# Batched node transposes and node products at the head of the graph convolution phase, with separate weight semaphores and a new PSUM bank plan

A Trainium2 kernel in raw Bass, reviewed for correctness before it was run.

## The reference

~~~python
import numpy as np
import jax
import jax.numpy as jnp
def _softmax(x, axis=-1):
    return jax.nn.softmax(x, axis=axis)
def _gelu(x):
    return jax.nn.gelu(x, approximate=True)
def _silu(x):
    return jax.nn.silu(x)
def _sigmoid(x):
    return jax.nn.sigmoid(x)
def _layernorm(x, axis=-1, eps=1e-05):
    m = jnp.mean(x, axis=axis, keepdims=True)
    v = jnp.var(x, axis=axis, keepdims=True)
    return (x - m) / jnp.sqrt(v + eps)
def _scatter_add(tgt, idx, src, axis=0):
    return tgt.at[idx].add(src)
def _segment_sum(src, seg, n):
    return jax.ops.segment_sum(src, seg, n)
kernel_name = 'mk_gnn_resnorm_d2_gnn_r32_57d555'
def setup_inputs(seed: int=0):
    np.random.seed(seed)
    _w = jnp.asarray
    def _rec_inputs():
        import jax
        import jax.numpy as jnp
        _gk = jax.random.key(seed)
        x = -0.0001006 + 1 * jax.random.normal(jax.random.fold_in(_gk, 1), (3125, 96), jnp.float32)
        _s = jax.random.randint(jax.random.fold_in(_gk, 2), (50000,), 0, 3125, jnp.int32)
        _d = jax.random.randint(jax.random.fold_in(_gk, 3), (50000,), 0, 3125, jnp.int32)
        _loop = jnp.arange(3125, dtype=jnp.int32)
        src = jnp.concatenate([_s, _d, _loop])
        dst = jnp.concatenate([_d, _s, _loop])
        _o = jnp.argsort(dst, stable=True)
        src = src[_o]
        dst = dst[_o]
        edge_attr_32 = 0.000196303 + 1.00016 * jax.random.normal(jax.random.fold_in(_gk, 12), (103125, 32), jnp.float32)
        edge_weight = jax.random.uniform(jax.random.fold_in(_gk, 14), (103125,), jnp.float32, 0.0, 1)
        return (x, src, dst, edge_attr_32, edge_weight)
    x, src, dst, edge_attr_32, edge_weight = _rec_inputs()
    def _L0_gnn_setup():
        import jax, jax.numpy as jnp
        import numpy as np
        N_NODES = 50000
        N_EDGES = 25000
        EMB = 96
        LAYER_NUM = 3
        key = jax.random.key(seed)
        k1, k2, k3, k4 = jax.random.split(key, 4)
        X = jax.random.normal(k1, (N_NODES, EMB), dtype=jnp.float32)
        vals = jax.random.uniform(k2, (N_EDGES,), dtype=jnp.float32)
        rows = jax.random.randint(k3, (N_EDGES,), 0, N_NODES, dtype=jnp.int64)
        cols = jax.random.randint(k4, (N_EDGES,), 0, N_NODES, dtype=jnp.int64)
        return {'X': X, 'vals': vals, 'rows': rows, 'cols': cols}
    _L0_gnn_all = _L0_gnn_setup()
    _L0_gnn_in = {k: v for k, v in _L0_gnn_all.items() if k in ()}
    del _L0_gnn_all
    def _L1_gnn_setup():
        import jax, jax.numpy as jnp
        import numpy as np
        N, E = (50000, 25000)
        DIN = DOUT = 96
        DE = 32
        def _egnn_conv(x, src, dst, edge_attr, W_msg, W_edge, W_root, b):
            msg = x[src] @ W_msg + edge_attr @ W_edge
            agg = jax.ops.segment_max(msg, dst, num_segments=x.shape[0])
            agg = jnp.where(jnp.isneginf(agg), 0.0, agg)
            return agg + x @ W_root + b
        key = jax.random.key(seed)
        ks = jax.random.split(key, 10)
        rn = lambda k, sh, sc: jax.random.normal(k, sh, jnp.float32) * sc
        return {'X': rn(ks[0], (N, DIN), 1.0), 'edge_index': jax.random.randint(ks[1], (2, E), 0, N, jnp.int32), 'edge_attr': rn(ks[2], (E, DE), 1.0), 'W1_msg': rn(ks[3], (DIN, DOUT), DIN ** (-0.5)), 'W1_edge': rn(ks[4], (DE, DOUT), DE ** (-0.5)), 'W1_root': rn(ks[5], (DIN, DOUT), DIN ** (-0.5)), 'b1': jnp.zeros((DOUT,), jnp.float32), 'W2_msg': rn(ks[6], (DOUT, DOUT), DOUT ** (-0.5)), 'W2_edge': rn(ks[7], (DE, DOUT), DE ** (-0.5)), 'W2_root': rn(ks[8], (DOUT, DOUT), DOUT ** (-0.5)), 'b2': jnp.zeros((DOUT,), jnp.float32)}
    _L1_gnn_all = _L1_gnn_setup()
    _L1_gnn_in = {k: v for k, v in _L1_gnn_all.items() if k in ('W1_msg', 'W1_edge', 'W1_root', 'b1', 'W2_msg', 'W2_edge', 'W2_root', 'b2')}
    del _L1_gnn_all
    return {'x': x, 'src': src, 'dst': dst, 'edge_attr_32': edge_attr_32, 'edge_weight': edge_weight, 'L1_gnn_W1_msg': _L1_gnn_in['W1_msg'], 'L1_gnn_W1_edge': _L1_gnn_in['W1_edge'], 'L1_gnn_W1_root': _L1_gnn_in['W1_root'], 'L1_gnn_b1': _L1_gnn_in['b1'], 'L1_gnn_W2_msg': _L1_gnn_in['W2_msg'], 'L1_gnn_W2_edge': _L1_gnn_in['W2_edge'], 'L1_gnn_W2_root': _L1_gnn_in['W2_root'], 'L1_gnn_b2': _L1_gnn_in['b2']}
def reference(x, src, dst, edge_attr_32, edge_weight, L1_gnn_W1_msg, L1_gnn_W1_edge, L1_gnn_W1_root, L1_gnn_b1, L1_gnn_W2_msg, L1_gnn_W2_edge, L1_gnn_W2_root, L1_gnn_b2):
    import jax
    import jax.numpy as jnp
    def _L0_gnn_ref(X, vals, rows, cols):
        import jax, jax.numpy as jnp
        import numpy as np
        N_NODES = 50000
        N_EDGES = 25000
        EMB = 96
        LAYER_NUM = 3
        N = X.shape[0]
        ego = X
        acc = X
        for _ in range(LAYER_NUM):
            msgs = vals[:, None] * ego[cols]
            agg = jax.ops.segment_sum(msgs, rows, num_segments=N)
            ego = agg + agg * ego
            acc = acc + ego
        return acc / jnp.asarray(LAYER_NUM + 1, dtype=X.dtype)
    def _L1_gnn_ref(X, edge_index, edge_attr, W1_msg, W1_edge, W1_root, b1, W2_msg, W2_edge, W2_root, b2):
        import jax, jax.numpy as jnp
        import numpy as np
        N, E = (50000, 25000)
        DIN = DOUT = 96
        DE = 32
        def _egnn_conv(x, src, dst, edge_attr, W_msg, W_edge, W_root, b):
            msg = x[src] @ W_msg + edge_attr @ W_edge
            agg = jax.ops.segment_max(msg, dst, num_segments=x.shape[0])
            agg = jnp.where(jnp.isneginf(agg), 0.0, agg)
            return agg + x @ W_root + b
        src, dst = (edge_index[0], edge_index[1])
        c1 = jax.nn.leaky_relu(_egnn_conv(X, src, dst, edge_attr, W1_msg, W1_edge, W1_root, b1))
        c2 = jax.nn.leaky_relu(_egnn_conv(c1, src, dst, edge_attr, W2_msg, W2_edge, W2_root, b2))
        return c2
    edge_index = jnp.stack([src, dst])
    x = _layernorm(x + _L0_gnn_ref(x, edge_weight, src, dst), axis=-1)
    x = _layernorm(x + _L1_gnn_ref(x, edge_index, edge_attr_32, L1_gnn_W1_msg, L1_gnn_W1_edge, L1_gnn_W1_root, L1_gnn_b1, L1_gnn_W2_msg, L1_gnn_W2_edge, L1_gnn_W2_root, L1_gnn_b2), axis=-1)
    return x
_drawn_inputs = setup_inputs
def setup_inputs(seed=0):
    import zlib
    import numpy as np
    out = dict(_drawn_inputs(seed))
    spreads = {'L1_gnn_b1': (0.0, 0.271), 'L1_gnn_b2': (0.0, 0.287)}
    factors = {}
    for name, (base, spread) in spreads.items():
        noise = np.random.default_rng([zlib.crc32(name.encode()), seed]).standard_normal(out[name].shape)
        drawn = base * np.exp(spread * noise) if base else spread * noise
        out[name] = jnp.asarray(drawn.astype(out[name].dtype))
    for name, factor in factors.items():
        out[name] = (out[name] * factor).astype(out[name].dtype)
    return out
~~~

## The kernel before

This version passed the check below.

Parts that the change does not touch are left out, as marked.

~~~python
from contextlib import ExitStack
import concourse.bass as bass
from concourse import mybir
F32, BF16, I32 = mybir.dt.float32, mybir.dt.bfloat16, mybir.dt.int32
ALU, ACT, AX = mybir.AluOpType, mybir.ActivationFunctionType, mybir.AxisListType
P = 128
N, D, E, DE = 3125, 96, 103125, 32
ROUNDS = 3
EPS = 1e-5
SLOPE = 0.01
NB = 128
NA = -(-N // NB)
SPAD = NA * NB
NP = 125
NT = N // NP
G = NP // NA
NG = N // G
GT = NG // NP
GK = NP // G
CH = 512
NC = -(-E // CH)
ROW = 32
EW = 26 * ROW
EP = P * EW
PROWS = EP // ROW
WR = 8
WIN = WR * ROW
HALF = WIN // P
STEPS = GK * HALF
DPAD = N
SKIP = float(1 << 24)
FAR = -3.3e38
U = 4
PE_TILE = 3
PE_SLOTS = (1, 3)
NPE = sum(c % U in PE_SLOTS for c in range(NC))
PE_ROWS = EP // CH // U * len(PE_SLOTS)
# ... lines 38 to 48 left out
def persistent(nc, ctx, m):
    def sb(name, shape, dt=F32):
        return ctx.enter_context(nc.sbuf_tensor(name, shape, dt))
# ... lines 52 to 66 left out
    def dram(name, shape, dt=F32):
        return nc.dram_tensor(name, shape, dt, kind="Internal").ap()
# ... lines 69 to 80 left out
def load_source_order(nc, m, eng, sem, src, padded):
# ... lines 82 to 87 left out
    eng.dma_start(idx[0:rest // 4, full, :],
                  src[full * CH:E - rest % 4].rearrange("(p j) -> p j", j=4)).then_inc(sem, 16)
    eng.dma_start(idx[rest // 4:rest // 4 + 1, full, 0:rest % 4], src[E - rest % 4:E].unsqueeze(0)).then_inc(sem, 16)
    return 48
def phase_count(nc, m):
    with ExitStack() as ctx:
        def sb(name, shape, dt=F32):
            return ctx.enter_context(nc.sbuf_tensor(name, shape, dt))
        def sem(name):
            return ctx.enter_context(nc.semaphore(name))
# ... lines 98 to 102 left out
        HT = 16
# ... lines 104 to 112 left out
        hist = ctx.enter_context(nc.psum_tensor("hist", [NA, NB], F32))
        carry = ctx.enter_context(nc.psum_tensor("carry", [NA, 1], F32))
        bad = ctx.enter_context(nc.psum_tensor("bad", [1, 1], F32))
# ... lines 116 to 124 left out
        LOADS = 6
        @block.sync
        def _(sp):
            def load(buf, arr, sem):
                sp.dma_start(buf[0:full, :], arr[0:full * EW].rearrange("(p e) -> p e", e=EW)).then_inc(sem, 16)
                sp.dma_start(buf[full:full + 1, 0:rest], arr[full * EW:E].unsqueeze(0)).then_inc(sem, 16)
            sp.wait_ge(s_fill, 2)
            load(m.dst_sb, m.dst, s_dst)
# ... lines 133 to 137 left out
            load(m.w_sb, m.w, s_load)
            sp.dma_start(m.x[:, :, :], m.x_in.rearrange("(k p) d -> p k d", p=NP)).then_inc(s_load, 16)
            sp.dma_start(m.seg[NC * CH:NC * CH + 1, :], m.zero[0:1, :]).then_inc(s_load, 16)
            sp.wait_ge(s_ends, 1)
            sp.dma_start(m.ends[1:1 + SPAD].rearrange("(a b) -> a b", b=NB), ends_i[:, :]).then_inc(s_out, 16)
            sp.dma_start(m.ends[0:1].unsqueeze(0), first[:, :]).then_inc(s_out, 16)
            sp.wait_ge(s_out, 32)
            sp.wait_ge(s_load, 16 * LOADS)
        @block.gpsimd
        def _(g):
            nc.gpsimd.memset(m.src_idx[:, :], 0).then_inc(s_idx0, 1)
            nc.gpsimd.iota(m.ramp[:, :], pattern=[[1, P]], base=0, channel_multiplier=0).then_inc(s_ramp, 1)
            nc.gpsimd.memset(m.ident[:, :], 0.0).then_inc(s_gz, 1)
            nc.gpsimd.memset(tri[:, :], 1.0).then_inc(s_gz, 1)
            g.wait_ge(s_gz, 2)
# ... lines 153 to 165 left out
        def _(v):
# ... lines 167 to 196 left out
            link(nc.vector.tensor_copy(cnt[:, :], hist[:, :]))
            nc.vector.tensor_tensor_scan(run[:, :], cnt[:, :], zeros[:, :], 0.0, ALU.add, ALU.add).then_inc(s_tot, 1)
            v.wait_ge(s_carry, 1)
            nc.vector.tensor_scalar(ends_i[:, :], run[:, :], carry[:, 0:1], None, ALU.add).then_inc(s_ends, 1)
            v.wait_ge(s_bad, 1)
            link(nc.vector.tensor_copy(m.unsorted[:, :], bad[:, :]))
        @block.tensor
        def _(pe):
            pe.sem_inc(s_ohfree, 2)
            n_slots = EW // HT
            def count(k, slot, first, last):
                pe.wait_ge(s_oh, (slot + 1) * 2)
                for t in range(HT):
                    mm = nc.tensor.matmul(hist[:, :], oh_a[k][:, :, t], oh_b[k][:, :, t],
                                          start=first and t == 0, stop=last and t == HT - 1)
                mm.then_inc(s_ohfree, 1)
            count(0, 0, True, False)
            count(1, 1, False, False)
# ... lines 215 to 219 left out
            pe.wait_ge(s_drop, 1)
            nc.tensor.matmul(bad[:, :], drops[:, :], m.ones[:, :], start=True, stop=True).then_inc(s_bad, 1)
            pe.wait_ge(s_tot, 1)
            pe.wait_ge(s_const, 2)
            nc.tensor.matmul(carry[:, :], tri[:, :], run[:, NB - 1:NB], start=True, stop=True).then_inc(s_carry, 1)
def phase_sort(nc, m):
    with ExitStack() as ctx:
        def sb(name, shape, dt=F32):
            return ctx.enter_context(nc.sbuf_tensor(name, shape, dt))
        def sem(name):
            return ctx.enter_context(nc.semaphore(name))
# ... lines 231 to 245 left out
        across = ctx.enter_context(nc.psum_tensor("across", [P, P], F32))
# ... lines 247 to 252 left out
        PUTS = 4
# ... lines 254 to 313 left out
        def _(v):
            with v.If(v.value_load(m.unsorted[0:1, 0:1]) != 0):
                STEPS_V = 7
                def rank_batch(t, more):
# ... lines 318 to 338 left out
                    link(nc.vector.tensor_scalar(skip[:, :], skip[:, :], -1.0, SKIP, ALU.add, ALU.mult))
                    nc.vector.tensor_tensor(nkey[:, :], skip[:, :], wide[:, 0:1], ALU.add).then_inc(s_rank, 1)
                    assert count[0] == STEPS_V
                columns(v, rank_batch)
        @block.tensor
        def _(pe):
            with pe.If(pe.value_load(m.unsorted[0:1, 0:1]) != 0):
                def turn(t, more):
                    pe.wait_ge(s_wide, t + 1)
                    nc.tensor.transpose(across[:, :], wide[:, :], m.ident[:, :]).then_inc(s_acr, 1)
                columns(pe, turn)
def phase_pack(nc, m):
    with ExitStack() as ctx:
        def sb(name, shape, dt=F32):
            return ctx.enter_context(nc.sbuf_tensor(name, shape, dt))
        def sem(name):
            return ctx.enter_context(nc.semaphore(name))
# ... lines 356 to 361 left out
        ps_src = ctx.enter_context(nc.psum_tensor("ps_src", [PE_ROWS, P], F32))
# ... lines 363 to 376 left out
        def _(pe):
            pe.wait_ge(s_tsrc, 1)
            nc.tensor.transpose(ps_src[:, :], tile_src[:, :], m.ident[:, :]).then_inc(s_psrc, 1)
        @block.vector
        def _(v):
# ... lines 382 to 392 left out
            nc.vector.scalar_tensor_tensor(out=pack[:, :, 1], in0=dst[:, :], scalar=float(NA), in1=part[:, :],
                                           op0=ALU.mult, op1=ALU.add).then_inc(s_packed, 1)
            nc.vector.tensor_copy(pack[:, :, 2], m.w_sb[:, :]).then_inc(s_packed, 1)
            link(nc.vector.tensor_tensor(flag[:, 1:EW], dst[:, 1:EW], dst[:, 0:EW - 1], ALU.not_equal))
# ... lines 397 to 400 left out
def phase_adjacency(nc, m):
    BS = 10
    NBT = STEPS // BS
    BP = 7
    BANKS = [4] * 6 + [1]
    NBK = len(BANKS)
    CLOSES = [(HALF * sum(BANKS[:k + 1]) - 1) // BS for k in range(NBK)]
    LAG = 2
# ... lines 409 to 415 left out
    with ExitStack() as ctx:
        def sb(name, shape, dt=F32):
            return ctx.enter_context(nc.sbuf_tensor(name, shape, dt))
        def sem(name):
            return ctx.enter_context(nc.semaphore(name))
# ... lines 421 to 440 left out
        pt = [ctx.enter_context(nc.psum_tensor(f"pt{k}", [P, 512], F32)) for k in range(8)]
# ... lines 442 to 450 left out
        CUT = 112
# ... lines 452 to 583 left out
        def _(pe):
            pe.wait_ge(s_over, 1)
            nc.tensor.matmul(pt[6][0:1, 0:1], overs[:, :], m.ones[0:NP, :], start=True, stop=True).then_inc(s_crowd, 1)
            def turn_slots(w):
                parts = win[:, w, :].rearrange("p (s c) -> p c s", c=3)
                pe.wait_ge(s_win[w], 16 * WR)
                for h in range(HALF):
                    if w * HALF + h > 0:
                        pe.wait_ge(s_ev, (w * HALF + h) * 3)
                    for c in range(3):
                        nc.tensor.transpose(turn_bank[:, c, 0:NP], parts[:, c, P * h:P * h + P],
                                            m.ident[0:NP, 0:NP]).then_inc(s_tr, 1)
            def tile(t):
                for k, groups in enumerate(BANKS):
                    if not known(t) or t > 0:
                        pe.wait_ge(s_rr, (t - 1) * NBK + k + 1)
                    for s in range(HALF * sum(BANKS[:k]), HALF * sum(BANKS[:k + 1])):
# ... lines 601 to 608 left out
                        if j == BS - 1:
                            mm.then_inc(s_used, 1)
                            if closes_bank:
                                pe.wait_ge(s_used, t * NBT + b + 1)
                                pe.sem_inc(s_done, 1)
                        elif closes_bank:
                            mm.then_inc(s_done, 1)
            for w in range(GT):
                turn_slots(w)
                over_tiles(pe, w, tile)
def phase_crowded(nc, m):
    with ExitStack() as ctx:
        def sb(name, shape, dt=F32):
            return ctx.enter_context(nc.sbuf_tensor(name, shape, dt))
        def sem(name):
            return ctx.enter_context(nc.semaphore(name))
# ... lines 625 to 638 left out
        across = ctx.enter_context(nc.psum_tensor("across_k", [P, P], F32))
        across_w = ctx.enter_context(nc.psum_tensor("across_w", [P, P], F32))
# ... lines 641 to 644 left out
        CELLS = N * SPAD
# ... lines 646 to 676 left out
        def _(v):
            with v.If(v.value_load(m.crowded[0:1, 0:1]) != 0):
# ... lines 679 to 683 left out
                STEPS_V = 9
                with v.Fori(0, EW) as t:
# ... lines 686 to 704 left out
                    link(nc.vector.tensor_tensor(new[:, :], old[:, :], sums[:, :], ALU.add))
                    nc.vector.tensor_tensor(nkey[:, :], skip[:, :], wide[:, 0:1], ALU.add).then_inc(s_new, 1)
                    assert count[0] == STEPS_V
        @block.tensor
        def _(pe):
            with pe.If(pe.value_load(m.crowded[0:1, 0:1]) != 0):
                with pe.Fori(0, EW) as t:
                    pe.wait_ge(s_wide, t + 1)
                    nc.tensor.transpose(across[:, :], wide[:, :], m.ident[:, :]).then_inc(s_acr, 1)
                    nc.tensor.transpose(across_w[:, :], wide_w[:, :], m.ident[:, :]).then_inc(s_acr, 1)
def layer_norm(nc, link, x, tmp, stats, out, s_var, s_root, v, n=1):
    shape = list(x.shape)
    mean, var = stats[:, 0, :], stats[:, 1, :]
    link(nc.vector.reduce_sum(mean, x, AX.X))
    link(nc.vector.tensor_scalar(mean, mean, 1.0 / D, None, ALU.mult))
    link(nc.vector.tensor_tensor(x, x, mean.unsqueeze(2).to_broadcast(shape), ALU.subtract))
    link(nc.vector.tensor_tensor(tmp, x, x, ALU.mult))
    link(nc.vector.reduce_sum(var, tmp, AX.X))
    nc.vector.tensor_scalar(var, var, 1.0 / D, None, ALU.mult).then_inc(s_var, 1)
    v.wait_ge(s_root, n)
    link(nc.vector.reciprocal(var, var))
    link(nc.vector.tensor_tensor(out, x, var.unsqueeze(2).to_broadcast(shape), ALU.mult))
def phase_propagate(nc, m):
    with ExitStack() as ctx:
        def sb(name, shape, dt=F32):
            return ctx.enter_context(nc.sbuf_tensor(name, shape, dt))
        def sem(name):
            return ctx.enter_context(nc.semaphore(name))
        UK = 5
        TURNS = NT // UK
# ... lines 735 to 742 left out
        pa = [ctx.enter_context(nc.psum_tensor(f"pa{k}", [P, 512], F32)) for k in range(8)]
# ... lines 744 to 750 left out
        SEG = [(512 * b, min(512, N - 512 * b)) for b in range(-(-N // 512))]
        TB = 5
# ... lines 753 to 773 left out
        def _(v):
# ... lines 775 to 777 left out
            with v.Fori(0, ROUNDS) as r:
# ... lines 779 to 784 left out
                for b in range(NT // TB):
                    v.wait_ge(s_tr, r * (NT // TB) + b + 1)
                    e = ego[:, b * TB:(b + 1) * TB, :]
                    g = pa[b][0:NP, 0:TB * D].rearrange("p (k d) -> p k d", d=D)
                    nc.vector.scalar_tensor_tensor(out=e, in0=e, scalar=1.0, in1=g, op0=ALU.add, op1=ALU.mult)\
                        .then_inc(s_upd, 1)
                v.wait_ge(s_upd, (r * 2 + 1) * (NT // TB))
                for b in range(NT // TB):
                    e, a = (t[:, b * TB:(b + 1) * TB, :] for t in (ego, acc))
                    nc.vector.tensor_tensor(a, a, e, ALU.add).then_inc(s_upd, 1)
                v.wait_ge(s_upd, (r + 1) * 2 * (NT // TB))
            link(nc.vector.scalar_tensor_tensor(out=acc[:, :, :], in0=acc[:, :, :], scalar=1.0 / (ROUNDS + 1),
                                                in1=m.x[:, :, :], op0=ALU.mult, op1=ALU.add))
            layer_norm(nc, link, acc[:, :, :], tmp[:, :, :], stats[:, :, :], m.x[:, :, :], s_ln, s_rt, v)
        @block.scalar
        def _(act):
            with act.Fori(0, ROUNDS) as r:
                for b, (c0, w) in enumerate(SEG):
                    act.wait_ge(s_agg, r * len(SEG) + b + 1)
                    nc.scalar.copy(agg_t[:, c0:c0 + w], pa[b][0:D, 0:w]).then_inc(s_out, 1)
            act.wait_ge(s_ln, 1)
            nc.scalar.activation(stats[:, 1, :], stats[:, 1, :], ACT.Sqrt, bias=m.eps[:, :]).then_inc(s_rt, 1)
        @block.tensor
        def _(pe):
            pe.sem_inc(s_afree, FREE0)
            def turn(r, i, first):
                for k in range(UK):
                    pe.wait_ge(s_slot, r * NT + i * UK + k + 1)
                    pe.wait_ge(s_at[k], (r * (TURNS - 1) + i + 1) * 32)
                    for b, (c0, w) in enumerate(SEG):
                        mm = nc.tensor.matmul(pa[b][0:D, 0:w], slot[k][:, :], at[k][:, c0:c0 + w],
                                              start=first and k == 0, stop=False)
                    mm.then_inc(s_afree, 1)
            with pe.Fori(0, ROUNDS) as r:
                turn(r, 0, True)
                with pe.Fori(1, TURNS - 1) as i:
                    turn(r, i, False)
                for k in range(UK):
                    pe.wait_ge(s_slot, (r + 1) * NT - UK + k + 1)
                pe.wait_ge(s_kept, 32 * UK)
                for b, (c0, w) in enumerate(SEG):
                    for k in range(UK):
                        mm = nc.tensor.matmul(pa[b][0:D, 0:w], slot[k][:, :], kept[k][:, c0:c0 + w], start=False,
                                              stop=k == UK - 1)
                    mm.then_inc(s_agg, 1)
                pe.wait_ge(s_agg, (r + 1) * len(SEG))
                pe.sem_inc(s_afree, UK)
                for b in range(NT // TB):
                    pe.wait_ge(s_out, r * len(SEG) + ((b + 1) * TB * NP - 1) // 512 + 1)
                    for j in range(TB):
                        t = b * TB + j
                        mm = nc.tensor.transpose(pa[b][0:NP, j * D:(j + 1) * D], agg_t[:, t * NP:(t + 1) * NP],
                                                 m.ident[0:D, 0:D])
                    mm.then_inc(s_tr, 1)
                pe.wait_ge(s_upd, (r * 2 + 1) * (NT // TB))
CONV_SEMS = ("w_zero", "xt_up", "xt_out", "y_up", "y_out", "idx_staged", "ea_up", "eat_rdy", "feat_up", "feat_out",
# ... lines 841 to 850 left out
def phase_conv(nc, m, layer, sems, x_in, w_msg, w_edge, w_root, bias, conv_out, final):
    with ExitStack() as ctx:
        def sb(name, shape, dt=F32):
            return ctx.enter_context(nc.sbuf_tensor(f"{name}_{layer}", shape, dt))
        def sem(name):
            return ctx.enter_context(nc.semaphore(f"{name}_{layer}"))
        L = len(PE_SLOTS)
        V = 2
        wmr = sb("wmr", [D, 2 * D])
        we = sb("we", [P, 4, D])
        bb = sb("bb", [NP, D])
        xt = sb("xt", [D, N])
        y_sb = sb("y_sb", [NP, NT, D])
        z = sb("z", [NP, NT, D])
        agg = sb("agg", [NP, NT, D])
        tmp = sb("tmp", [NP, NT, D])
        stats = sb("stats", [NP, 2, NT])
        gi = [sb(f"gi{k}", [P, 4], I32) for k in range(U)]
        got = [sb(f"got{k}", [P, 4, D]) for k in range(U)]
        ea = [sb(f"ea{k}", [P, 4 * DE]) for k in range(U)]
        eat = [sb(f"eat{k}", [P, P]) for k in range(V)]
        mk = [sb(f"mk{k}", [D, CH], BF16) for k in range(U)]
        sc = [sb(f"sc{k}", [D, CH]) for k in range(U)]
        so = [sb(f"so{k}", [P, 4, D]) for k in range(V)]
        y_parts = sb("y_parts", [NP, NT, 3, D], BF16)
        hot = [sb(f"hot{k}", [NP, NT, P], BF16) for k in range(L)]
        parts = [sb(f"parts{k}", [P, 3 * D]) for k in range(L)]
        feat = [sb(f"feat{k}", [D, CH]) for k in range(V)]
        msg = [sb(f"msg{k}", [D, CH]) for k in range(V)]
        def banks(name, n):
            return [ctx.enter_context(nc.psum_tensor(f"{name}{k}_{layer}", [P, 512], F32)) for k in range(n)]
        ps_f, ps_r, ps_e, ps_g, ps_o = banks("ps_f", V), banks("ps_r", V), banks("ps_e", 1)[0], banks("ps_g", 1)[0], banks("ps_o", V)
        s_wl, s_ys = sem("w_in"), sem("y_stored")
        TG = 5
        s_agg = [sem(f"agg_in{g}") for g in range(NT // TG)]
        s_got = [sem(f"rows_in{k}") for k in range(U)]
        s_in = [sem(f"chunk_in{k}") for k in range(U)]
        s_sw = [sem(f"seg_stored{k}") for k in range(V)]
        (s_wz, s_t, s_te, s_y, s_ye, s_idx, s_eup, s_eat, s_fup, s_fout, s_rup, s_msg, s_scan, s_up, s_so, s_yp, s_hot,
         s_pg, s_gout, s_sum1, s_sum, s_end, s_dv) = (sems[n] for n in CONV_SEMS)
        if final:
            s_ln, s_rt, s_res, s_out = (sem(n) for n in ("var", "root", "result", "result_out"))
        else:
            s_tab = sem("tables_rdy")
        mask_c = m.mask.rearrange("p e -> (p e)")
        LAG = 2
        LOOPS = NC // U
        def over_chunks(eng, body):
            for k in range(U):
                body(0, k)
            with eng.Fori(1, LOOPS) as i:
                for k in range(U):
                    body(i, k)
            for k in range(NC - LOOPS * U):
                body(LOOPS, k)
        def step(i, k, ahead):
            k += ahead
            return i + k // U, k % U
        def known(i):
            return isinstance(i, int)
        def gathers(k):
            return [j for j in range(4) if k not in PE_SLOTS or j != PE_TILE]
        def turn_of(i, k):
            return i * L + PE_SLOTS.index(k), PE_SLOTS.index(k)
        def has_pe_tile(i, k):
            return k in PE_SLOTS and exists(i, k)
        def arrived(i, k):
            return (i + 1) * 32 + (16 if known(i) and i * U + k == NC - 1 else 0)
        def exists(i, k):
            return not known(i) or i * U + k < NC
        xt_bank = ps_f + ps_r
        yz_bank = ps_o + [ps_e, ps_g]
        YG = 5
        block = ctx.enter_context(nc.Block())
        @block.sync
        def _(sp):
            sp.dma_start(wmr[:, 0:D], w_msg).then_inc(s_wl, 16)
            sp.dma_start(wmr[:, D:2 * D], w_root).then_inc(s_wl, 16)
            sp.dma_start(bb[:, :], bias.unsqueeze(0).to_broadcast([NP, D])).then_inc(s_wl, 16)
            sp.wait_ge(s_wz, 1)
            for j in range(4):
                sp.dma_start(we[j * DE:(j + 1) * DE, j, :], w_edge).then_inc(s_wl, 16)
            if not final:
                for p0, p1 in ((0, 112), (112, NP)):
                    sp.dma_start(m.pe_srcs[p0:p1, :], m.pe_src.rearrange("h e -> (h e)")[0:PE_ROWS * P].unsqueeze(0)
                                 .to_broadcast([p1 - p0, PE_ROWS * P])).then_inc(s_tab, 16)
            y_rows = m.y.rearrange("(k p) d -> p k d", p=NP)
            for t in range(0, NT, YG):
                sp.wait_ge(s_ye, t + YG)
                sp.dma_start(y_rows[:, t:t + YG, :], y_sb[:, t:t + YG, :]).then_inc(s_ys, 16)
            def load(i, k):
                c = i * U + k
                edge = c * CH if known(i) else sp.snap(c * CH)
                if not known(i) or i > 0:
                    sp.wait_ge(s_scan, c + 1 - U)
                if not known(i) or c < NC - 1:
                    sp.dma_start(ea[k][:, :], m.ea_s[bass.ds(edge, CH), :].rearrange("(p j) f -> p (j f)", j=4))\
                        .then_inc(s_in[k], 16)
                else:
                    n = E - edge
                    sp.dma_start(ea[k][0:n // 4, :], m.ea_s[edge:edge + n // 4 * 4, :].rearrange("(p j) f -> p (j f)", j=4))\
                        .then_inc(s_in[k], 16)
                    sp.dma_start(ea[k][n // 4:n // 4 + 1, 0:n % 4 * DE],
                                 m.ea_s[edge + n // 4 * 4:E, :].rearrange("(o j) f -> o (j f)", o=1)).then_inc(s_in[k], 16)
                sp.dma_start(mk[k][:, :], mask_c[bass.ds(edge, CH)].unsqueeze(0).to_broadcast([D, CH])).then_inc(s_in[k], 16)
            over_chunks(sp, load)
            if final:
                rows = m.out.rearrange("(k p) d -> p k d", p=NP)
                for g in range(NT // TG):
                    t = slice(g * TG, (g + 1) * TG)
                    sp.wait_ge(s_res, g + 1)
                    sp.dma_start(rows[:, t, :], agg[:, t, :]).then_inc(s_out, 16)
                sp.wait_ge(s_out, 16 * (NT // TG))
        @block.gpsimd
        def _(g):
            nc.gpsimd.memset(we[:, :, :], 0.0).then_inc(s_wz, 1)
            if not final:
                nc.gpsimd.iota(m.node[:, :, :], pattern=[[NP, NT], [0, P]], base=0, channel_multiplier=1).then_inc(s_wz, 1)
            g.wait_ge(s_ys, 16 * (NT // YG))
            def gather(i, k):
                g.wait_ge(s_idx, i * U + k + 1)
                g.nop(nofuse=True)
                for j in gathers(k):
                    g.indirect_dma_start(got[k][:, j, :], None, m.y,
                                         bass.IndirectOffsetOnAxis(ap=gi[k][:, j:j + 1], axis=0)).then_inc(s_got[k], 16)
            over_chunks(g, gather)
            g.wait_ge(s_end, 1)
            for t in range(NT):
                g.indirect_dma_start(agg[:, t, :], None, m.seg,
                                     bass.IndirectOffsetOnAxis(ap=m.end_idx[:, t:t + 1], axis=0)).then_inc(s_agg[t // TG], 16)
            for g_in in s_agg:
                g.wait_ge(g_in, 16 * TG)
        @block.vector
        def _(v):
            link = Chain(v, s_dv)
            def stage(i, k):
                nc.vector.tensor_copy(gi[k][:, :], m.src_idx[:, bass.ds((i * U + k) * 4, 4)]).then_inc(s_idx, 1)
            for k in range(U):
                stage(0, k)
            v.wait_ge(s_wl, 16 * 7)
            for t in range(NT):
                v.wait_ge(s_y, t + 1)
                bank = yz_bank[t % 4]
                nc.vector.tensor_copy(y_sb[:, t, :], bank[0:NP, 0:D])
                nc.vector.tensor_tensor(z[:, t, :], bank[0:NP, D:2 * D], bb[:, :], ALU.add).then_inc(s_ye, 1)
            link(nc.vector.memset(sc[U - 1][:, CH - 1:CH], 0.0))
            v.wait_ge(s_ye, NT)
            rest = y_sb
            for part in range(3):
                link(nc.vector.tensor_copy(y_parts[:, :, part, :], rest[:, :, :]))
                if part < 2:
                    link(nc.vector.tensor_tensor(tmp[:, :, :], rest[:, :, :], y_parts[:, :, part, :], ALU.subtract))
                    rest = tmp
            v.sem_inc(s_yp, 1)
            if not final:
                v.wait_ge(s_tab, 32)
                v.wait_ge(s_wz, 2)
            def find(i, k):
                n, b = turn_of(i, k)
                if not known(i) or n >= L:
                    v.wait_ge(s_pg, n + 1 - L)
                nc.vector.tensor_tensor(hot[b][:, :, :], m.node[:, :, :],
                                        m.pe_srcs[:, bass.ds(n * P, P)].unsqueeze(1).to_broadcast([NP, NT, P]),
                                        ALU.is_equal).then_inc(s_hot, 1)
            def add_parts(i, k):
                n, b = turn_of(i, k)
                row = got[k][:, PE_TILE, :]
                v.wait_ge(s_gout, n + 1)
                nc.vector.tensor_tensor(row, parts[b][:, 0:D], parts[b][:, D:2 * D], ALU.add).then_inc(s_sum1, 1)
                v.wait_ge(s_sum1, n + 1)
                nc.vector.tensor_tensor(row, row, parts[b][:, 2 * D:3 * D], ALU.add).then_inc(s_sum, 1)
            for k in PE_SLOTS:
                find(0, k)
            def scan(i, k):
# ... lines 1025 to 1030 left out
                v.wait_ge(s_fout, c + 1)
                nc.vector.tensor_tensor(msg[k % V][:, :], feat[k % V][:, :], ps_r[k % V][0:D, :], ALU.add).then_inc(s_msg, 1)
                v.wait_ge(s_msg, c + 1)
                v.wait_ge(s_in[k], arrived(i, k))
# ... lines 1035 to 1038 left out
                nc.vector.tensor_tensor_scan(sc[k][:, :], mk[k][:, :], msg[k % V][:, :], sc[k - 1][:, CH - 1:CH],
                                             ALU.add, ALU.max).then_inc(s_scan, 1)
                if has_pe_tile(*step(i, k, 5)):
                    find(*step(i, k, 5))
            over_chunks(v, scan)
            for g in range(NT // TG):
                t = slice(g * TG, (g + 1) * TG)
                v.wait_ge(s_agg[g], 16 * TG)
                link(nc.vector.tensor_tensor(z[:, t, :], z[:, t, :], agg[:, t, :], ALU.add))
                res = tmp if final else conv_out
                link(nc.vector.scalar_tensor_tensor(out=res[:, t, :], in0=z[:, t, :], scalar=SLOPE, in1=z[:, t, :],
                                                    op0=ALU.mult, op1=ALU.max))
                if final:
                    link(nc.vector.tensor_tensor(z[:, t, :], tmp[:, t, :], m.x[:, t, :], ALU.add))
                    layer_norm(nc, link, z[:, t, :], tmp[:, t, :], stats[:, :, t], agg[:, t, :], s_ln, s_rt, v, g + 1)
                    v.sem_inc(s_res, 1)
        @block.scalar
        def _(act):
            for t in range(NT):
                act.wait_ge(s_t, t + 1)
                nc.scalar.copy(xt[:, t * NP:(t + 1) * NP], xt_bank[t % 4][0:D, 0:NP]).then_inc(s_te, 1)
            def features_out(i, k):
                c = i * U + k
                act.wait_ge(s_eup, c + 1)
                if not known(i) or c >= V:
                    act.wait_ge(s_fup, c + 1 - V)
                nc.scalar.copy(eat[k % V][:, :], ps_e[:, 0:P]).then_inc(s_eat, 1)
            def products_out(i, k):
                c = i * U + k
                act.wait_ge(s_fup, c + 1)
                if not known(i) or c >= V:
                    act.wait_ge(s_msg, c + 1 - V)
                nc.scalar.copy(feat[k % V][:, :], ps_f[k % V][0:D, :]).then_inc(s_fout, 1)
            def maxima_out(i, k):
                c = i * U + k
                edge = c * CH if known(i) else act.snap(c * CH)
                act.wait_ge(s_up, c + 1)
                if not known(i) or c >= V:
                    act.wait_ge(s_sw[k % V], i * (U // V) * 16 + k // V * 16)
                nc.scalar.copy(so[k % V][:, :, :], ps_o[k % V][:, 0:4 * D].rearrange("p (j d) -> p j d", d=D)).then_inc(s_so, 1)
                act.wait_ge(s_so, c + 1)
                act.dma_start(m.seg[bass.ds(edge, CH), :].rearrange("(p j) d -> p (j d)", j=4),
                              so[k % V][:, :, :].rearrange("p j d -> p (j d)")).then_inc(s_sw[k % V], 16)
            def rows_out(i, k):
                n, b = turn_of(i, k)
                act.wait_ge(s_pg, n + 1)
                if not known(i) or n >= L:
                    act.wait_ge(s_sum, n + 1 - L)
                nc.scalar.copy(parts[b][:, :], ps_g[:, 0:3 * D]).then_inc(s_gout, 1)
            features_out(0, 0)
            def chunk(i, k):
                if has_pe_tile(*step(i, k, 1)):
                    rows_out(*step(i, k, 1))
                if exists(*step(i, k, 1)):
                    features_out(*step(i, k, 1))
                products_out(i, k)
                if not known(i) or i * U + k >= LAG:
                    maxima_out(*step(i, k, -LAG))
            over_chunks(act, chunk)
            for n in range(LAG, 0, -1):
                maxima_out(*step(LOOPS, NC % U, -n))
            for k in range(V):
                act.wait_ge(s_sw[k], (NC - k + V - 1) // V * 16)
            act.sem_inc(s_end, 1)
            if final:
                for g in range(NT // TG):
                    var = stats[:, 1, g * TG:(g + 1) * TG]
                    act.wait_ge(s_ln, g + 1)
                    nc.scalar.activation(var, var, ACT.Sqrt, bias=m.eps[:, :]).then_inc(s_rt, 1)
        @block.tensor
        def _(pe):
            AHEAD = 3
            pe.wait_ge(s_wl, 16 * 7)
            for t in range(NT + AHEAD):
                if t < NT:
                    if t >= 4:
                        pe.wait_ge(s_te, t - 3)
                    nc.tensor.transpose(xt_bank[t % 4][0:D, 0:NP], x_in[:, t, :], m.ident[0:NP, 0:NP]).then_inc(s_t, 1)
                if t >= AHEAD:
                    n = t - AHEAD
                    pe.wait_ge(s_te, n + 1)
                    if n >= 4:
                        pe.wait_ge(s_ye, n - 3)
                    nc.tensor.matmul(yz_bank[n % 4][0:NP, 0:2 * D], xt[:, n * NP:(n + 1) * NP], wmr[:, :],
                                     start=True, stop=True).then_inc(s_y, 1)
            pe.wait_ge(s_ye, NT)
            def turn_features(i, k):
                c = i * U + k
                pe.wait_ge(s_in[k], arrived(i, k))
                if not known(i) or c >= 1:
                    pe.wait_ge(s_eat, c)
                nc.tensor.transpose(ps_e[:, 0:P], ea[k][:, :], m.ident[:, :]).then_inc(s_eup, 1)
            def products(i, k):
                c = i * U + k
                pe.wait_ge(s_eat, c + 1)
                if not known(i) or c >= V:
                    pe.wait_ge(s_fout, c + 1 - V)
                cols = ps_f[k % V][0:D, :].rearrange("d (p j) -> d j p", j=4)
                for j in range(4):
                    mm = nc.tensor.matmul(cols[:, j, :], we[:, j, :], eat[k % V][:, :], start=j == 0, stop=j == 3,
                                          skip_group_check=True)
                mm.then_inc(s_fup, 1)
            def turn_rows(i, k):
                c = i * U + k
# ... lines 1143 to 1145 left out
                if k in PE_SLOTS:
                    pe.wait_ge(s_sum, turn_of(i, k)[0] + 1)
                cols = ps_r[k % V][0:D, :].rearrange("d (p j) -> d j p", j=4)
                for j in range(4):
                    mm = nc.tensor.transpose(cols[:, j, :], got[k][:, j, :], m.ident[:, :])
                mm.then_inc(s_rup, 1)
            def turn_maxima(i, k):
                c = i * U + k
                pe.wait_ge(s_scan, c + 1)
                if not known(i) or c >= V:
                    pe.wait_ge(s_so, c + 1 - V)
                cols = sc[k][:, :].rearrange("d (p j) -> d j p", j=4)
                for j in range(4):
                    mm = nc.tensor.transpose(ps_o[k % V][:, j * D:(j + 1) * D], cols[:, j, :], m.ident[0:D, 0:D])
                mm.then_inc(s_up, 1)
            def gather_rows(i, k):
                n, b = turn_of(i, k)
# ... lines 1163 to 1165 left out
                for t in range(NT):
                    mm = nc.tensor.matmul(ps_g[:, 0:3 * D], hot[b][:, t, :],
                                          y_parts[:, t, :, :].rearrange("p c d -> p (c d)"), start=t == 0, stop=t == NT - 1)
                mm.then_inc(s_pg, 1)
            pe.wait_ge(s_yp, 1)
            turn_features(0, 0)
# ... lines 1172 to 1184 left out
def gnn_program(nc, x, src, dst, edge_attr, edge_weight, weights, out):
    with ExitStack() as ctx:
        m = Mem()
        m.x_in, m.src, m.dst, m.ea, m.w, m.out = x, src, dst, edge_attr, edge_weight, out
        persistent(nc, ctx, m)
        phase_count(nc, m)
# ... lines 1191 to 1195 left out
        c1 = ctx.enter_context(nc.sbuf_tensor("c1", [NP, NT, D], F32))
        m.pe_srcs = ctx.enter_context(nc.sbuf_tensor("pe_srcs", [NP, PE_ROWS * P], mybir.dt.int16))
        m.node = ctx.enter_context(nc.sbuf_tensor("node", [NP, NT, P], mybir.dt.int16))
        sems = {n: ctx.enter_context(nc.semaphore(n)) for n in CONV_SEMS}
        phase_conv(nc, m, 1, sems, m.x, *weights[0:4], c1, False)
        phase_clear(nc, sems)
        phase_conv(nc, m, 2, sems, c1, *weights[4:8], None, True)
_INS = ["x", "src", "dst", "edge_attr_32", "edge_weight",
        "L1_gnn_W1_msg", "L1_gnn_W1_edge", "L1_gnn_W1_root", "L1_gnn_b1",
        "L1_gnn_W2_msg", "L1_gnn_W2_edge", "L1_gnn_W2_root", "L1_gnn_b2"]
def kernel(**inputs):
# ... lines 1207 to 1211 left out
    for name in _INS:
        a = np.ascontiguousarray(inputs[name])
        arrays[f"in_{name}"] = a
        args.append(nc.dram_tensor(f"in_{name}", a.shape, mybir.dt.from_np(a.dtype), kind="ExternalInput").ap())
    out = nc.dram_tensor("out_x", (N, D), F32, kind="ExternalOutput").ap()
    gnn_program(nc, *args[:5], args[5:], out)
    return run(nc, [arrays], core_ids=[0]).results[0]["out_x"]
~~~

## The change

The start of each convolution transposes the node features and multiplies them by the message and root weights. The change does this with fewer, larger PSUM evacuations: four transposes fill a bank before ScalarE copies it, and five node tiles of products fill a bank before VectorE copies it. The message product `y` is finished first, so that its store and its bfloat16 parts start early, and the root product `z` follows, mostly in banks that the transposes have released. The node weights get their own semaphore, so transposes start at once and products do not wait for the bias and edge weights.

~~~diff
--- before.py
+++ after.py
@@ -879,9 +879,9 @@
         msg = [sb(f"msg{k}", [D, CH]) for k in range(V)]
         def banks(name, n):
             return [ctx.enter_context(nc.psum_tensor(f"{name}{k}_{layer}", [P, 512], F32)) for k in range(n)]
         ps_f, ps_r, ps_e, ps_g, ps_o = banks("ps_f", V), banks("ps_r", V), banks("ps_e", 1)[0], banks("ps_g", 1)[0], banks("ps_o", V)
-        s_wl, s_ys = sem("w_in"), sem("y_stored")
+        s_wn, s_wl, s_ys = sem("node_w_in"), sem("edge_w_in"), sem("y_stored")
         TG = 5
         s_agg = [sem(f"agg_in{g}") for g in range(NT // TG)]
         s_got = [sem(f"rows_in{k}") for k in range(U)]
         s_in = [sem(f"chunk_in{k}") for k in range(U)]
@@ -917,16 +917,19 @@
         def arrived(i, k):
             return (i + 1) * 32 + (16 if known(i) and i * U + k == NC - 1 else 0)
         def exists(i, k):
             return not known(i) or i * U + k < NC
+        TX = 4
+        YG = 5
+        XT, YT = -(-NT // TX), NT // YG
         xt_bank = ps_f + ps_r
-        yz_bank = ps_o + [ps_e, ps_g]
-        YG = 5
+        y_bank = ps_o + [ps_e, ps_g]
+        z_bank = xt_bank + [ps_o[1]]
         block = ctx.enter_context(nc.Block())
         @block.sync
         def _(sp):
-            sp.dma_start(wmr[:, 0:D], w_msg).then_inc(s_wl, 16)
-            sp.dma_start(wmr[:, D:2 * D], w_root).then_inc(s_wl, 16)
+            sp.dma_start(wmr[:, 0:D], w_msg).then_inc(s_wn, 16)
+            sp.dma_start(wmr[:, D:2 * D], w_root).then_inc(s_wn, 16)
             sp.dma_start(bb[:, :], bias.unsqueeze(0).to_broadcast([NP, D])).then_inc(s_wl, 16)
             sp.wait_ge(s_wz, 1)
             for j in range(4):
                 sp.dma_start(we[j * DE:(j + 1) * DE, j, :], w_edge).then_inc(s_wl, 16)
@@ -935,9 +938,9 @@
                     sp.dma_start(m.pe_srcs[p0:p1, :], m.pe_src.rearrange("h e -> (h e)")[0:PE_ROWS * P].unsqueeze(0)
                                  .to_broadcast([p1 - p0, PE_ROWS * P])).then_inc(s_tab, 16)
             y_rows = m.y.rearrange("(k p) d -> p k d", p=NP)
             for t in range(0, NT, YG):
-                sp.wait_ge(s_ye, t + YG)
+                sp.wait_ge(s_ye, t // YG + 1)
                 sp.dma_start(y_rows[:, t:t + YG, :], y_sb[:, t:t + YG, :]).then_inc(s_ys, 16)
             def load(i, k):
                 c = i * U + k
                 edge = c * CH if known(i) else sp.snap(c * CH)
@@ -986,23 +989,27 @@
             def stage(i, k):
                 nc.vector.tensor_copy(gi[k][:, :], m.src_idx[:, bass.ds((i * U + k) * 4, 4)]).then_inc(s_idx, 1)
             for k in range(U):
                 stage(0, k)
-            v.wait_ge(s_wl, 16 * 7)
-            for t in range(NT):
-                v.wait_ge(s_y, t + 1)
-                bank = yz_bank[t % 4]
-                nc.vector.tensor_copy(y_sb[:, t, :], bank[0:NP, 0:D])
-                nc.vector.tensor_tensor(z[:, t, :], bank[0:NP, D:2 * D], bb[:, :], ALU.add).then_inc(s_ye, 1)
+            for n in range(YT):
+                v.wait_ge(s_y, n + 1)
+                nc.vector.tensor_copy(y_sb[:, n * YG:(n + 1) * YG, :],
+                                      y_bank[n % 4][0:NP, 0:YG * D].rearrange("p (t d) -> p t d", d=D)).then_inc(s_ye, 1)
             link(nc.vector.memset(sc[U - 1][:, CH - 1:CH], 0.0))
-            v.wait_ge(s_ye, NT)
+            v.wait_ge(s_ye, YT)
             rest = y_sb
             for part in range(3):
                 link(nc.vector.tensor_copy(y_parts[:, :, part, :], rest[:, :, :]))
                 if part < 2:
                     link(nc.vector.tensor_tensor(tmp[:, :, :], rest[:, :, :], y_parts[:, :, part, :], ALU.subtract))
                     rest = tmp
             v.sem_inc(s_yp, 1)
+            v.wait_ge(s_wl, 16 * 5)
+            for n in range(YT):
+                v.wait_ge(s_y, YT + n + 1)
+                nc.vector.tensor_tensor(z[:, n * YG:(n + 1) * YG, :],
+                                        z_bank[n][0:NP, 0:YG * D].rearrange("p (t d) -> p t d", d=D),
+                                        bb[:, :].unsqueeze(1).to_broadcast([NP, YG, D]), ALU.add).then_inc(s_ye, 1)
             if not final:
                 v.wait_ge(s_tab, 32)
                 v.wait_ge(s_wz, 2)
             def find(i, k):
@@ -1053,11 +1060,12 @@
                     layer_norm(nc, link, z[:, t, :], tmp[:, t, :], stats[:, :, t], agg[:, t, :], s_ln, s_rt, v, g + 1)
                     v.sem_inc(s_res, 1)
         @block.scalar
         def _(act):
-            for t in range(NT):
-                act.wait_ge(s_t, t + 1)
-                nc.scalar.copy(xt[:, t * NP:(t + 1) * NP], xt_bank[t % 4][0:D, 0:NP]).then_inc(s_te, 1)
+            for n in range(XT):
+                c0, c1 = n * TX * NP, min((n + 1) * TX * NP, N)
+                act.wait_ge(s_t, n + 1)
+                nc.scalar.copy(xt[:, c0:c1], xt_bank[n % 4][0:D, 0:c1 - c0]).then_inc(s_te, 1)
             def features_out(i, k):
                 c = i * U + k
                 act.wait_ge(s_eup, c + 1)
                 if not known(i) or c >= V:
@@ -1106,23 +1114,38 @@
                     act.wait_ge(s_ln, g + 1)
                     nc.scalar.activation(var, var, ACT.Sqrt, bias=m.eps[:, :]).then_inc(s_rt, 1)
         @block.tensor
         def _(pe):
-            AHEAD = 3
-            pe.wait_ge(s_wl, 16 * 7)
-            for t in range(NT + AHEAD):
-                if t < NT:
-                    if t >= 4:
-                        pe.wait_ge(s_te, t - 3)
-                    nc.tensor.transpose(xt_bank[t % 4][0:D, 0:NP], x_in[:, t, :], m.ident[0:NP, 0:NP]).then_inc(s_t, 1)
-                if t >= AHEAD:
-                    n = t - AHEAD
-                    pe.wait_ge(s_te, n + 1)
+            def node_products(bank, t, cols):
+                return nc.tensor.matmul(bank[0:NP, t % YG * D:(t % YG + 1) * D], xt[:, t * NP:(t + 1) * NP], wmr[:, cols],
+                                        start=True, stop=True)
+            for n in range(XT + 2):
+                if n < XT:
                     if n >= 4:
-                        pe.wait_ge(s_ye, n - 3)
-                    nc.tensor.matmul(yz_bank[n % 4][0:NP, 0:2 * D], xt[:, n * NP:(n + 1) * NP], wmr[:, :],
-                                     start=True, stop=True).then_inc(s_y, 1)
-            pe.wait_ge(s_ye, NT)
+                        pe.wait_ge(s_te, n - 3)
+                    for t in range(n * TX, min((n + 1) * TX, NT)):
+                        mm = nc.tensor.transpose(xt_bank[n % 4][0:D, t % TX * NP:(t % TX + 1) * NP], x_in[:, t, :],
+                                                 m.ident[0:NP, 0:NP])
+                    mm.then_inc(s_t, 1)
+                if n >= 2:
+                    if n == 2:
+                        pe.wait_ge(s_wn, 16 * 2)
+                    pe.wait_ge(s_te, n - 1)
+                    for t in range((n - 2) * TX, min((n - 1) * TX, NT)):
+                        q = t // YG
+                        if t % YG == 0 and q >= 4:
+                            pe.wait_ge(s_ye, q - 3)
+                        mm = node_products(y_bank[q % 4], t, slice(0, D))
+                        if t % YG == YG - 1:
+                            mm.then_inc(s_y, 1)
+            for t in range(NT):
+                if t == (NT // YG - 1) * YG:
+                    pe.wait_ge(s_ye, 2)
+                mm = node_products(z_bank[t // YG], t, slice(D, 2 * D))
+                if t % YG == YG - 1:
+                    mm.then_inc(s_y, 1)
+            pe.wait_ge(s_ye, 2 * YT)
+            pe.wait_ge(s_wl, 16 * 5)
             def turn_features(i, k):
                 c = i * U + k
                 pe.wait_ge(s_in[k], arrived(i, k))
                 if not known(i) or c >= 1:
~~~

## The check

The check is the build for the chip, then a run in the instruction-level simulator with its race detector on. The run must end, and the outputs must be finite and agree with the reference within bounds. The ways it can end:

A. it passes
B. a data race: two accesses to the same memory (SBUF, PSUM or DRAM) that nothing orders, a PSUM bank conflict among them
C. a semaphore race: a wait that different increments can meet, or an increment or clear that is not ordered with a wait and can change what the wait sees
D. deadlock or hang: instructions wait on each other for ever, whether the build finds the cycle, the simulator stops, or the run times out
E. NaN or inf turns up in an output or on the way
F. wrong values: finite, but they differ from the reference by more than the check allows
G. a read of memory that was never written or still holds another tile's data, or an access out of bounds
H. the build refuses the kernel: no space, an operand or instruction that the hardware rules do not allow, or a check of the builder such as low-precision accumulation
I. the chip stops the program with an error

## The review, before the run

Sizes: `NT` = 25, `TX` = 4, `XT` = 7, `YG` = `YT` = 5. A transpose bank holds 4·125 = 500 fp32 and a product bank 5·96 = 480. Both fit 512.

**Bank plan (most risk).** `xt_bank` is f0, f1, r0, r1; `y_bank` is o0, o1, e, g; `z_bank` is f0, f1, r0, r1, o1.
- Transpose chunks 4 to 6 reuse f0, f1, r0 behind `pe.wait_ge(s_te, n - 3)`, that is values 1 to 3. Each shows that ScalarE's copy of chunk n-4 is done.
- Product group 4 reuses o0 behind `pe.wait_ge(s_ye, q - 3)` = 1, the copy of group 0.
- The z groups 0 to 3 overwrite the transpose banks. The last trip, n = 8, has waited `pe.wait_ge(s_te, n - 1)` = 7, so all seven copies are finished.
- z group 4 goes to o1, last holding y group 1. At t = 20 the code waits `pe.wait_ge(s_ye, 2)`, which is exactly that copy.
- The chunk loop reuses all eight banks only after `pe.wait_ge(s_ye, 2 * YT)`, which covers every VectorE read.

VectorE reads a bank only after `s_y` marks the group's last matmul, and PE does not return to that bank before the waits above. No two engines share a bank unordered, even on disjoint columns.

**Counts.**
- `s_t`: 7 increments; ScalarE waits 1 to 7. Chunk 6 holds only t = 24, and its copy covers columns 3000 to 3125.
- `s_te`: 7 increments. Products of chunk n-2 wait for n-1, so the needed `xt` columns are present.
- `s_y`: y groups close at t = 4, 9, 14, 19, 24, giving 1 to 5; z gives 6 to 10. VectorE waits `n + 1`, then `YT + n + 1`.
- `s_ye`: 5 from y copies, then 5 from z adds, all by VectorE in order. SP's `t // YG + 1` matches the stored group.
- `s_wn`: two DMAs, waited at 32. `s_wl`: bias plus four edge blocks, waited at 80. Both waits need the full sum, so no partial DMA completion can satisfy them.

**Deadlock.** SP issues all weight loads before its first `s_ye` wait. They need only `s_wz` from GpSimd. PE's `s_ye` wait at t = 20 of the y products needs group 0, closed at t = 4. VectorE's z adds need `s_wl` and PE's z products, neither of which needs them. No cycle.

**Dropped waits.** PE now transposes before any weight arrives. It needs only `x_in` and `m.ident`, written in earlier blocks. The old `s_wl` wait ordered nothing against the writer of `x_in`, so the block boundary already had to.

VectorE has no direct wait on its own z adds before the tail reads `z`. The order goes through PE's wait for 10, then `s_eup`, `s_eat`, `s_fup`, `s_fout`, and finally `v.wait_ge(s_fout, c + 1)`. `y_sb` is read back behind `v.wait_ge(s_ye, YT)`.

**PSUM flags.** Each node product is a one-matmul group with `start=True, stop=True`. The PSUM Partial Sum Buffer page of the Trainium skill says a later start in the bank clears status bits, not data, so earlier columns survive. Several transposes per bank already occur in `turn_rows`.

**Shapes and numerics.** `bb` broadcasts to [125, 5, 96]; each add takes one PSUM input. The 500-byte column offsets are fp32-aligned, and `turn_rows` already starts at odd words. All columns read are written. Splitting 192 product columns into two 96-column passes leaves each dot product unchanged.

Least trust: the five-way `z_bank`, especially o1, along with the omitted end of the PE block, which could still name the removed `AHEAD`. Every visible use of `AHEAD` was in the replaced loop.

Chances: A 91%, B 3%, C 1.5%, D 1%, E 0.3%, F 1%, G 0.7%, H 1.3%, I 0.2%.

Forecast: A

## The result

The version passed the check.

## Which parts matter

Each of these was run through the same check:

- the change without its part at lines 927 to 939 (from `sp.dma_start(wmr[:, 0:D], w_msg).then_inc(s_wl, 16)`) of the kernel before: deadlocked ("DeadlockException: Deadlock detected! / simulate(): machine quiescent with 19 timeline(s) still parked — deadlock: /   core 0 I-3709: parked on SemWait { wait: SyncWait { sync_type: semaphore, id: 194, ant_name: Some("y_out"), wait_mode: sem_ge_imm, wait_value: Some(5), wait_reg: None }, receive_overhead_ns: 0 }")

## Why

The version passed, so every wait was met and the race detector found no unordered accesses on that run. The reasons follow, riskiest place first.

**Semaphore counts between SP and PE.** The run without the part at lines 927 to 939 decides this place. Leaving that part out restores two old pieces: both `wmr` loads increment `s_wl`, and SP waits with `sp.wait_ge(s_ye, t + YG)`. Nothing then increments `s_wn`.

In code order, PE reaches `pe.wait_ge(s_wn, 16 * 2)` at n = 2, before its first node product. SP has all its weight loads earlier in its stream, and only then its first `s_ye` wait. PE therefore waits for an increment that no instruction makes. VectorE waits at `v.wait_ge(s_y, n + 1)` for PE's first product group, and SP waits for VectorE's copies.

The one parked line printed names `y_out` with value 5. `y_out` is `s_ye`, and 5 is SP's restored wait at t = 0. VectorE also has a wait for 5, `v.wait_ge(s_ye, YT)`, but by the code it is still at `s_y` then.

The second restored piece would be fatal alone. `s_ye` now ends at 10 per layer, and the old waits are 5, 10, 15, 20 and 25, so SP would stop at 15 (not run).

**Why `wmr` has its own semaphore.** `s_wn` gets two DMAs and is waited at 32. `s_wl` gets five and is waited at 80. Each wait asks for the full sum. A wait for 32 on one shared semaphore of 112 could be met by pieces of other loads; the DMA: Bandwidth & Descriptors page of the Trainium skill says a DMA's increments arrive engine by engine (not run).

**Transpose banks.** Chunks 4 to 6 return to three banks behind `pe.wait_ge(s_te, n - 3)`. The z groups 0 to 3 take all four banks. That is safe because the trip n = 8 waited `pe.wait_ge(s_te, n - 1)`, which is 7, so ScalarE has made every copy. A smaller value there would let z overwrite a chunk still being copied, and would let a product read `xt` columns not yet written (not run).

**Bank o1.** It holds y group 1 and then z group 4. At t = 20 the code waits `pe.wait_ge(s_ye, 2)`, the copy of group 1. The last y group waited only for 1, so without this line PE could write o1 during that copy (not run).

**Handover to the chunk loop.** `pe.wait_ge(s_ye, 2 * YT)` is 10: five y copies and five z adds. Waiting for 5 would by itself cover only the y copies (not run). This wait also orders the tail's reads of `z`, through `s_eup`, `s_eat`, `s_fup`, `s_fout` and `v.wait_ge(s_fout, c + 1)`.

**Columns and values.** A transpose bank uses 4·125 = 500 columns and a product bank 5·96 = 480. The short last chunk is cut with `min(..., N)`. Splitting the product by columns leaves each dot product the same.

**Not settled.** The bank plan was not run with a part left out, so its waits are closed by reading and by the pass alone. The deadlock run removed two pieces together; value 5 fits the missing `s_wn` increments, but only one of 19 parked timelines is printed.

## On a chip

Nothing shown ran on a chip, so whether the batched copies save time there is open. The Partial Sum Buffer page of the Trainium skill says that two engines in one bank and quadrant at once raise an error and spoil data, so on a chip the bank plan rests on the same `s_t`, `s_te`, `s_y` and `s_ye` waits.

## The review in hindsight

The forecast was right. The deciding step was the count of both sides of each semaphore with the new batch sizes: "`s_ye`: 5 from y copies, then 5 from z adds", with SP's `t // YG + 1` matched to the stored group, and `s_wn` at two DMAs against a wait of 32. The run with the SP part left out deadlocks in that area.

The bank walk was sound too. It found that o1 needs the copy of y group 1 and tied that to `pe.wait_ge(s_ye, 2)`.

It placed the least trust in `z_bank` and the omitted PE lines. The only run with a part left out does not test either, so it neither supports nor refutes that ranking.

One small gap: the review did not discuss the lifetime of the new `s_wn` across the two layers. It is made by `sem(...)` with the layer in its name, just as `s_wl` is, while the shared counters come from `CONV_SEMS` and have `phase_clear` between the layers. That comparison would have covered the point as far as the printed code goes; how such a semaphore starts at zero in the second layer is not printed.

## What to carry to other kernels

When work is batched and each batch still adds 1, a semaphore that counted items starts to count batches, and every wait on it must be recounted in the same edit, on engines that do none of the batching too. Write the final value of each semaphore beside the largest wait on it; a semaphore split in two needs its increments moved together with its waits. The run with the old SP lines shows the result of a partial edit: a deadlock whose printed line names a semaphore downstream of the wait that nothing can meet.
